# A change to a kernel

A Trainium2 kernel in raw Bass. Each change is traced through the code before it is run; then its result is given, and at the end why.

## The inputs

The reference program's inputs, by name, type and shape:

~~~text
x: float32 [4, 1024, 256]
ctx_768: float32 [4, 64, 192]
L0_xattn_Wq: float32 [256, 256]
L0_xattn_bq: float32 [256]
L0_xattn_Wk: float32 [192, 256]
L0_xattn_bk: float32 [256]
L0_xattn_Wv: float32 [192, 256]
L0_xattn_bv: float32 [256]
L0_ffn_Wg: float32 [8, 256]
L0_ffn_W1: float32 [8, 256, 1024]
L0_ffn_b1: float32 [8, 1024]
L0_ffn_W2: float32 [8, 1024, 256]
L0_ffn_b2: float32 [8, 256]
~~~

## The kernel

This version passes the check below. Parts that the changes do not touch are left out, as marked.

~~~python
from contextlib import ExitStack
import concourse.bass as bass
from concourse import mybir
P = 128
F32 = mybir.dt.float32
F32R = mybir.dt.float32r
BF16 = mybir.dt.bfloat16
I32 = mybir.dt.int32
ALU = mybir.AluOpType
ACT = mybir.ActivationFunctionType
AX = mybir.AxisListType
EPS = 1e-5
ROUNDER = 12582912.0
TOP_K = 2
CAP_RATIO = 1.05
def upto(value):
    return max(value, 0) if isinstance(value, int) else value
def xattn_moe(nc, x, ctx, Wq, bq, Wk, bk, Wv, bv, Wg, W1, b1, W2, b2, out):
    B, S, D = x.shape
    T = B * S
    KEYS, CD = ctx.shape[1:]
    E, _, H = W1.shape
    C = int(round(TOP_K * T * CAP_RATIO / E))
    TILES = T // P
    PAIRS = TILES // 2
    PB = PAIRS // B
    KD = D // P
    HC = H // P
    CR = CD - P
    ST = -(-C // P)
    UT = 3
    UE = ST // UT
    LAST = (C - (ST - 1) * P + 1) // 2 * 2
    SLOTS = ST * P
    UNITS = E * UE
    BODY = 2 * UE
    ROW = D + E
    NT = E * ST
    KG = KEYS + E
    CH = 8
    EARLY = TILES - CH
    assert TILES == 4 * CH
    CHOICES = TOP_K * E
    assert KD == 2 and PB == 4 and ST % UT == 0 and UE == 3 and KEYS == 64 and P < CD <= 2 * P and TILES % 2 == 0
    with ExitStack() as stack:
        def sb(name, shape, dt=F32):
            return stack.enter_context(nc.sbuf_tensor(name, shape, dt))
        def sem(name):
            return stack.enter_context(nc.semaphore(name))
        rows_dram = nc.dram_tensor("rows_scratch", (T + P, ROW), F32).ap()
        bank = [stack.enter_context(nc.psum_tensor(f"bank{i}", [P, 512], F32)) for i in range(8)]
        ps_xT, ps_score, ps_pT, ps_att = bank[0], bank[1], bank[2], bank[3:5]
        ps_prefix, ps_total, ps_table = bank[5], bank[6], bank[7]
        ps_up, ps_turn, ps_y = bank[0:3], bank[3:5], bank[5:8]
        ident = sb("ident", [P, P])
        zeros = sb("zeros", [P, ROW])
        b1_sb = sb("b1_sb", [E * HC, P])
        b1T = sb("b1T", [P, E * HC])
        slot_token = sb("slot_token", [P, NT], I32)
        unit_token = sb("unit_token", [P, BODY, UT], I32)
        w1_raw = sb("w1_raw", [P, KD, H])
        w2_raw = sb("w2_raw", [P, HC, D])
        w1_hi = [sb(f"w1_hi{i}", [P, KD, H], F32R) for i in range(2)]
        w1_lo = [sb(f"w1_lo{i}", [P, KD, H], F32R) for i in range(2)]
        w2_hi = [sb(f"w2_hi{i}", [P, HC, D], F32R) for i in range(2)]
        w2_lo = [sb(f"w2_lo{i}", [P, HC, D], F32R) for i in range(2)]
        b2_wide = sb("b2_wide", [P, 2, D])
        gathered = sb("gathered", [P, 3, UT, ROW])
        early = ExitStack()
        def tmp(name, shape, dt=F32):
            return early.enter_context(nc.sbuf_tensor(name, shape, dt))
        iota_slot = tmp("iota_slot", [P, P, CH], BF16)
        iota_tile = tmp("iota_tile", [P, NT, CH], BF16)
        tile_no = tmp("tile_no", [P, TILES], BF16)
        iota_e8 = tmp("iota_e8", [P, TILES, E])
        row1 = tmp("row1", [P, 1])
        trash = tmp("trash", [P, NT])
        before = tmp("before", [P, P], BF16)
        ones_bf = tmp("ones_bf", [P, P], BF16)
        ones = tmp("ones", [P, P])
        zeros_bf = tmp("zeros_bf", [P, 4 * NT], BF16)
        mean_w = tmp("mean_w", [P, P])
        minus_half = tmp("minus_half", [P, 2])
        scan_keep = tmp("scan_keep", [P, CHOICES * (TILES + 1)])
        wq_sb = tmp("wq_sb", [P, KD, D])
        wk_sb = tmp("wk_sb", [P, 2, D])
# ... lines 87 to 138 left out
        running = tmp("running", [P, CHOICES * (TILES + 1)])
        late_total = tmp("late_total", [P, CHOICES, CH + 1])
        place = tmp("place", [P, CHOICES, TILES])
        picked = tmp("picked", [P, CHOICES, TILES])
        count = tmp("count", [P, TOP_K, TILES])
        over = tmp("over", [P, TOP_K, TILES])
        slot = tmp("slot", [P, TOP_K, TILES])
        tile_f = tmp("tile_f", [P, TOP_K, TILES])
        slot_lo = tmp("slot_lo", [P, TOP_K, TILES], BF16)
        tile_of = tmp("tile_of", [P, TOP_K, TILES], BF16)
        slot_hot = tmp("slot_hot", [P, TOP_K, P, CH], BF16)
        tile_hot = tmp("tile_hot", [P, TOP_K, NT, CH], BF16)
        tokens_hot = tmp("tokens_hot", [P, TOP_K, 2, NT, CH], BF16)
        table = tmp("table", [P, TOP_K, 2, NT])
        table0 = tmp("table0", [P, TOP_K, NT])
        table1 = tmp("table1", [P, NT])
        table2 = tmp("table2", [P, NT])
        early.close()
        gate_of = sb("gate_of", [P, 3, UT])
        in_hi = [sb(f"in_hi{i}", [P, KD, UT * P], F32R) for i in range(2)]
        in_lo = [sb(f"in_lo{i}", [P, KD, UT * P], F32R) for i in range(2)]
        h_f32 = sb("h_f32", [P, 3, UT * P])
        h_hi = [sb(f"h_hi{i}", [P, HC, UT * P], F32R) for i in range(2)]
        h_lo = [sb(f"h_lo{i}", [P, HC, UT * P], F32R) for i in range(2)]
        y_sum = sb("y_sum", [P, UT, D])
        y_out = sb("y_out", [P, UT, D])
        ctx_in, wk_in, wq_in, wv_in = sem("ctx_in"), sem("wk_in"), sem("wq_in"), sem("wv_in")
        bq_in, b1_in, wg_in = sem("bq_in"), sem("b1_in"), sem("wg_in")
        consts = sem("consts")
        zeroed = sem("zeroed")
        filled = sem("filled")
        prep_pe = sem("prep_pe")
        ctxT_copied, ctxT_doubled, wqT_copied, key_made = sem("ctxT_copied"), sem("ctxT_doubled"), sem("wqT_copied"), sem("key_made")
        wg_centred, small_copied, bq_wide_made, bv_wide_made = sem("wg_centred"), sem("small_copied"), sem("bq_wide_made"), sem("bv_wide_made")
        a_copied, c_copied, a_centred = sem("a_copied"), sem("c_copied"), sem("a_centred")
        wvT_copied, vg_copied, values_zeroed, values_made = sem("wvT_copied"), sem("vg_copied"), sem("values_zeroed"), sem("values_made")
        pool_waits, act_waits, dve_waits, pe_waits = sem("pool_waits"), sem("act_waits"), sem("dve_waits"), sem("pe_waits")
# ... lines 176 to 180 left out
        probs_made, pT_made, pT_copied, att_made = sem("probs_made"), sem("pT_made"), sem("pT_copied"), sem("att_made")
        pinv_made, x1_made, stats2_made, mv2_made = sem("pinv_made"), sem("x1_made"), sem("stats2_made"), sem("mv2_made")
        var2_made, rstd2_made, shift2_made = sem("var2_made"), sem("rstd2_made"), sem("shift2_made")
        rows0_made, rows1_made = sem("rows0_made"), sem("rows1_made")
        x1_stored = [sem(f"x1_stored{i}") for i in range(2)]
        rows_stored = [sem(f"rows_stored{i}") for i in range(2)]
        gmax_made, gsub_made, gexp_made, gsum_made, ginv_made, gates_made, rows_gated = (
            sem("gmax_made"), sem("gsub_made"), sem("gexp_made"), sem("gsum_made"), sem("ginv_made"),
            sem("gates_made"), sem("rows_gated"))
        route = sem("route")
        counts_made = sem("counts_made")
        token_rows_made = sem("token_rows_made")
        tile_hot_made, hot_made, hot_free = sem("tile_hot_made"), sem("hot_made"), sem("hot_free")
        table_made, slots_ready = sem("table_made"), sem("slots_ready")
        w1_in, w2_in = sem("w1_in"), sem("w2_in")
        b2_in = [sem("b2_in0"), sem("b2_in1")]
        w1_hi_made, w1_lo_made, w2_hi_made, w2_lo_made = sem("w1_hi_made"), sem("w1_lo_made"), sem("w2_hi_made"), sem("w2_lo_made")
        rows_in = [sem(f"rows_in{i}") for i in range(3)]
        unit_token_made, gate_copied = sem("unit_token_made"), sem("gate_copied")
        turned, in_hi_made, in_lo_made = sem("turned"), sem("in_hi_made"), sem("in_lo_made")
        up_made, gelu_made, h_hi_made, h_lo_made = sem("up_made"), sem("gelu_made"), sem("h_hi_made"), sem("h_lo_made")
        down_made, y_summed, y_ready, y_added = sem("down_made"), sem("y_summed"), sem("y_ready"), sem("y_added")
        x_pairs = x.rearrange("b s d -> (b s) d").rearrange("(n t p) d -> n p t d", t=2, p=P)
        out_pairs = out[0:T, :].rearrange("(n t p) d -> n p t d", t=2, p=P)
        rows_batches = rows_dram[0:T, :].rearrange("(n t p) d -> n p t d", t=4, p=P)
        w1_view = W1.rearrange("e (k p) h -> e p k h", p=P)
        w2_view = W2.rearrange("e (c p) d -> e p c d", p=P)
        def one(view, i):
            if isinstance(i, int):
                return view[i]
            names = "abc"[:len(view.shape) - 1]
            return view[bass.ds(i, 1)].rearrange(f"o {' '.join(names)} -> (o {names[0]}) {' '.join(names[1:])}")
        def cols(ap, start, size):
            return ap[:, start:start + size] if isinstance(start, int) else ap[:, bass.ds(start, size)]
        def steps_of_part1(eng, step):
            for s in range(PB):
                step(0, s, [s - lag >= 0 for lag in range(5)])
            with eng.Fori(1, PAIRS // PB) as it:
                for j in range(PB):
                    step(it, j, [True] * 5)
            for s in range(PAIRS, PAIRS + PB):
                step(PAIRS // PB, s - PAIRS, [s - lag < PAIRS for lag in range(5)])
        def gates_due(it, j):
            return j % 2 == 1 and not (isinstance(it, int) and it == 0)
        def gate_batch(it, j):
            return 2 * it + (j - 3) // 2
        def steps_of_part3(eng, step):
            with eng.Fori(0, UNITS // BODY - 1) as it:
                for u in range(BODY):
                    step(it, u, False)
            for u in range(BODY):
                step(UNITS // BODY - 1, u, True)
        def scan_rows(buf):
            at = CHOICES * EARLY
            return ((buf[:, 0:at].rearrange("p (m t) -> p m t", m=CHOICES), EARLY),
                    (buf[:, at:at + CHOICES * (CH + 1)].rearrange("p (m t) -> p m t", m=CHOICES), CH + 1))
        def count_cols(ps, late):
            at = CHOICES * EARLY
            return ps[:, at:at + CHOICES * CH] if late else ps[:, 0:at]
        def tile_rows(u, j):
            return LAST if u % UE == UE - 1 and j == UT - 1 else P
        def unit_cols(u):
            return (UT - 1) * P + tile_rows(u, UT - 1)
        value_batches = ((), (0,), (1,), (2, 3))
        assert B == 4
# ... lines 246 to 248 left out
        def _(sp):
            def load_x(pair, ring):
                sp.dma_start(x_sb[:, ring, :, 0:D], one(x_pairs, pair)).then_inc(x_in[ring], 16)
            sp.dma_start(ctx_sb[:], ctx.rearrange("b k c -> (b k) c").rearrange("(n p) c -> p n c", p=P)).then_inc(ctx_in, 16)
            sp.dma_start(wk_sb[:, 0, 0:D], Wk[0:P, :]).then_inc(wk_in, 16)
            sp.dma_start(wk_sb[0:CR, 1, 0:D], Wk[P:CD, :]).then_inc(wk_in, 16)
            sp.dma_start(wq_sb[:], Wq.rearrange("(k p) h -> p k h", p=P)).then_inc(wq_in, 16)
            with nc.allow_non_contiguous_dma(reason="two columns of 128 biases"):
                sp.dma_start(bk_sb[:], bk.rearrange("(k p) -> p k", p=P)).then_inc(wk_in, 16)
                sp.dma_start(bq_sb[:], bq.rearrange("(k p) -> p k", p=P)).then_inc(bq_in, 16)
                sp.dma_start(bv_col[:], bv.rearrange("(k p) -> p k", p=P)).then_inc(wv_in, 16)
            sp.dma_start(wg_sb[:], Wg).then_inc(wg_in, 16)
            sp.dma_start(b1_sb[:], b1.rearrange("e (c p) -> (e c) p", p=P)).then_inc(b1_in, 16)
            load_x(0, 0)
            sp.dma_start(wv_sb[:, 0, 0:D], Wv[0:P, :]).then_inc(wv_in, 16)
            sp.dma_start(wv_sb[0:CR, 1, 0:D], Wv[P:CD, :]).then_inc(wv_in, 16)
            sp.dma_start(bv_sb[:, 0:D], bv.rearrange("(o d) -> o d", o=1).to_broadcast([P, D])).then_inc(wv_in, 16)
            sp.wait_ge(zeroed, 1)
            quarter = P // 4
            for i, stored in enumerate(x1_stored + rows_stored):
                sp.dma_start(rows_dram[T + i * quarter:T + (i + 1) * quarter, :], zeros[0:quarter, :]).then_inc(stored, 16)
            def load_w1(e):
                sp.dma_start(w1_raw[:], one(w1_view, e)).then_inc(w1_in, 16)
            def load_w2(e):
                sp.dma_start(w2_raw[:], one(w2_view, e)).then_inc(w2_in, 16)
            def load_b2(e, ring):
                sp.dma_start(b2_wide[:, ring], (b2[e:e + 1] if isinstance(e, int) else b2[bass.ds(e, 1)]).to_broadcast([P, D])).then_inc(b2_in[ring], 16)
            def step1(it, j, on):
                pair = 4 * it + j
                if on[0] and not (isinstance(it, int) and pair == 0):
                    sp.wait_ge(x1_made, upto(pair - 3))
                    load_x(pair, j)
                if on[4]:
                    sp.wait_ge(x1_made, pair - 3)
                    sp.dma_start(one(out_pairs, pair - 4), x1[:, j % 2, :, 0:D]).then_inc(x1_stored[j % 2], 16)
                if isinstance(it, int) and it == 0 and j == 3:
                    load_w1(0)
                    load_w2(0)
                    load_b2(0, 0)
            steps_of_part1(sp, step1)
            def step3(it, u, last):
                e = 2 * it + u // UE
                if last and u >= UE:
                    return
                if u % UE == 0:
                    sp.wait_ge(w1_hi_made, 4 * e + 4)
                    sp.wait_ge(w1_lo_made, 4 * e + 4)
                    load_w1(e + 1)
                    sp.wait_ge(w2_hi_made, 4 * e + 4)
                    sp.wait_ge(w2_lo_made, 4 * e + 4)
                    load_w2(e + 1)
                    sp.wait_ge(y_summed, UT * UE * e + UT)
                    load_b2(e + 1, (u // UE + 1) % 2)
            steps_of_part3(sp, step3)
            sp.wait_ge(y_added, 16 * (UT * UNITS + UT))
        @block.gpsimd
        def _(pool):
            n = 0
            def const(ins):
                nonlocal n
                n += 1
                ins.then_inc(consts, 1)
            small = dict(allow_small_or_imprecise_dtypes=True)
            pool.sem_inc(rows0_made, 1)
            pool.wait_ge(zeroed, 2)
            for start, stop in ((0, 48), (48, 96), (96, P)):
                pool.dma_start(out[T + start:T + stop, :], zeros[start:stop, 0:D]).then_inc(y_added, 16)
            const(pool.affine_select(out=ident[:], in_=ones[:], compare_op=ALU.is_equal, fill=0.0, base=0, pattern=[[-1, P]], channel_multiplier=1))
            const(pool.memset(minus_half[:], -0.5))
            const(pool.iota(iota_slot[:], [[1, P], [0, CH]], base=0, channel_multiplier=0, **small))
            const(pool.iota(iota_tile[:], [[1, NT], [0, CH]], base=0, channel_multiplier=0, **small))
            const(pool.iota(tile_no[:], [[1, TILES]], base=0, channel_multiplier=0, **small))
# ... lines 321 to 331 left out
            pool.memset(v_sb[:], 0.0).then_inc(values_zeroed, 1)
            const(pool.memset(gathered[:], 0.0))
            pool.wait_ge(consts, n)
            def step1(it, j, on):
                pair = 4 * it + j
                if on[0]:
                    r = j % 2
                    pool.wait_ge(mv1_made, pair + 1)
                    pool.wait_ge(score_scaled, upto(pair - 1))
                    pool.sem_inc(pool_waits, 1)
                    pool.tensor_scalar(var1[:, r], mv1[:, r, :, 1], 1.0, EPS, ALU.mult, ALU.add).then_inc(var1_made, 1)
                    pool.wait_ge(var1_made, pair + 1)
                    pool.tensor_tensor(rstd1[:, r], var1[:, r], minus_half[:], ALU.pow).then_inc(rstd1_made, 1)
                if on[3]:
                    r, ring = (j - 3) % 2, (j - 3) % 4
                    pool.wait_ge(mv2_made, pair - 2)
                    pool.wait_ge(rows1_made, upto(pair - 3))
                    pool.sem_inc(pool_waits, 1)
                    pool.tensor_scalar(var2[:, r], mv2[:, r, :, 1], 1.0, EPS, ALU.mult, ALU.add)
                    pool.tensor_scalar(nmean2[:, r], mv2[:, r, :, 0], -1.0, 0.0, ALU.mult, ALU.add).then_inc(var2_made, 1)
# ... lines 352 to 355 left out
                    pool.wait_ge(shift2_made, pair - 2)
                    pool.wait_ge(rows_stored[ring // 2], 16 * (it + (j - 3) // 4 + 1))
                    pool.sem_inc(pool_waits, 1)
                    pool.tensor_scalar(rows[:, ring, 0], x1[:, r, 0], rstd2[:, r, 0:1], shift2[:, r, 0:1], ALU.mult, ALU.add).then_inc(rows0_made, 1)
            steps_of_part1(pool, step1)
            def unit_tokens(it, u):
                unit, index = BODY * it + u, u % BODY
                pool.tensor_copy(unit_token[:, index], cols(slot_token, UT * unit, UT)).then_inc(unit_token_made, 1)
            def gather(it, u, j):
                ring, index, n_rows = u % 3, u % BODY, tile_rows(u, j)
                if j == 0:
                    pool.wait_ge(unit_token_made, BODY * it + u + 1)
                    pool.sem_inc(pool_waits, 1)
                pool.indirect_dma_start(
                    gathered[0:n_rows, ring, j, :], None, rows_dram[:, :],
                    bass.IndirectOffsetOnAxis(ap=unit_token[0:n_rows, index, j:j + 1], axis=0),
                ).then_inc(rows_in[ring], 16)
            for ring in range(2):
                pool.wait_ge(rows_stored[ring], 16 * (PAIRS // 4 + 1))
            for ring in range(2):
                pool.wait_ge(x1_stored[ring], 16 * (PAIRS // 2 + 1))
            pool.wait_ge(slots_ready, 1)
            for u in range(3):
                unit_tokens(0, u)
                for j in range(UT):
                    gather(0, u, j)
            def step3(it, u, last):
                unit = BODY * it + u
                more = not last or u + 3 < BODY
                if more:
                    pool.wait_ge(turned, unit + 1)
                    pool.wait_ge(gate_copied, unit + 1)
                    unit_tokens(it, u + 3)
                for j in range(UT):
                    if more:
                        gather(it, u + 3, j)
                    n_rows, tile = tile_rows(u, j), UT * unit + j
                    pool.wait_ge(y_ready, tile + UT + 1)
                    pool.wait_ge(y_added, 16 * (tile + UT))
                    pool.sem_inc(pool_waits, 1)
                    pool.indirect_dma_start(
                        out[:, :], bass.IndirectOffsetOnAxis(ap=unit_token[0:n_rows, u, j:j + 1], axis=0),
                        y_out[0:n_rows, j, :], None, compute_op=ALU.add,
                    ).then_inc(y_added, 16)
            steps_of_part3(pool, step3)
        @block.scalar
        def _(act):
            act.sem_inc(rows1_made, 1)
            act.wait_ge(ctxT_copied, 2)
            for n, part in ((0, P), (1, CR)):
                act.copy(ctxT_twice[0:part, n], ctxT[0:part, n, :].rearrange("p (b o k) -> p b o k", b=B, o=1).to_broadcast([part, B, 2, KEYS])).then_inc(ctxT_doubled, 1)
            def w1_high(e, par, b):
                w1h, raw = (a[:].rearrange("p k (b h) -> p (k b) h", b=2) for a in (w1_hi[par], w1_raw))
                act.copy(w1h[:, b], raw[:, b]).then_inc(w1_hi_made, 1)
            def w2_high(e, par, b):
                w2h, raw = (a[:].rearrange("p (b c) d -> p b (c d)", b=4) for a in (w2_hi[par], w2_raw))
                act.copy(w2h[:, b], raw[:, b]).then_inc(w2_hi_made, 1)
            def token_rows(chunk):
                for k in range(TOP_K):
                    act.wait_ge(tile_hot_made, 2 * chunk + k + 1)
                    act.wait_ge(hot_free, 2 * chunk + k + 1)
                    act.activation(tokens_hot[:, k, 0], tile_hot[:, k], ACT.Copy, scale=row1[:]).then_inc(token_rows_made, 1)
            def step1(it, j, on):
# ... lines 419 to 432 left out
                if on[4]:
                    r = j % 2
                    act.wait_ge(shift2_made, pair - 3)
                    act.wait_ge(rows_stored[j // 2], 16 * it)
                    act.sem_inc(act_waits, 1)
                    act.activation(rows[:, j, 1], x1[:, r, 1], ACT.Identity, scale=rstd2[:, r, 1:2], bias=shift2[:, r, 1:2]).then_inc(rows1_made, 1)
                if gates_due(it, j):
# ... lines 440 to 448 left out
                    ins.then_inc(probs_made, 1)
                if isinstance(it, int) and it == PAIRS // PB:
                    if j == 0:
                        act.wait_ge(w1_in, 16)
                        for b in range(4):
                            w1_high(0, 0, b)
                    if j == 1:
                        act.wait_ge(w2_in, 16)
                        for b in range(4):
                            w2_high(0, 0, b)
                    if j == 2:
                        token_rows(0)
                if gates_due(it, j):
                    act.wait_ge(rows_gated, gate_batch(it, j))
                    act.dma_start(one(rows_batches, gate_batch(it, j) - 1), rows[:, j - 1:j + 1].rearrange("p n t d -> p (n t) d")).then_inc(rows_stored[j // 2], 16)
            steps_of_part1(act, step1)
            for chunk in range(1, TILES // CH):
                token_rows(chunk)
            def input_high(it, u):
                unit, N = BODY * it + u, unit_cols(u)
                for k in range(KD):
                    act.wait_ge(turned, unit + 1)
                    act.wait_ge(up_made, upto(HC * (unit - 1) + 1))
                    act.copy(in_hi[u % 2][:, k, 0:N], ps_turn[k][:, 0:N]).then_inc(in_hi_made, 1)
            def gelu(it, u, c):
                unit, N = BODY * it + u, unit_cols(u)
                e, chunk = 2 * it + u // UE, HC * u + c
                n = HC * unit + c
                act.wait_ge(up_made, n + 2)
                act.wait_ge(h_lo_made, upto(n - 2))
                act.sem_inc(act_waits, 1)
                act.activation(h_f32[:, chunk % 3, 0:N], ps_up[chunk % 3][:, 0:N], ACT.Gelu, bias=cols(b1T, HC * e + c, 1)).then_inc(gelu_made, 1)
            act.wait_ge(small_copied, 3)
            input_high(0, 0)
            for c in range(HC):
                if c == HC // 2:
                    input_high(0, 1)
                gelu(0, 0, c)
            def scale(it, u, j):
                unit, m = BODY * it + u, tile_rows(u, j)
                act.wait_ge(y_added, 16 * (UT * unit + j + 1))
                act.wait_ge(y_summed, UT * (unit + 1) + j + 1)
                act.sem_inc(act_waits, 1)
                act.activation(y_out[0:m, j], y_sum[0:m, j], ACT.Copy, scale=gate_of[0:m, u % 3, j:j + 1]).then_inc(y_ready, 1)
            def step3(it, u, last):
                unit = BODY * it + u
                e, par = 2 * it + u // UE, (u // UE + 1) % 2
                for c in range(HC):
                    if not last or u + 1 < BODY:
                        gelu(it, u + 1, c)
                    if c % 2 == 1 and (not last or u < UE):
                        if u % UE == 0:
                            act.wait_ge(w1_in, 16 * (e + 2))
                            act.wait_ge(up_made, HC * unit + 1)
                            w1_high(e + 1, par, c // 2)
                        if u % UE == 1:
                            act.wait_ge(w2_in, 16 * (e + 2))
                            act.wait_ge(down_made, upto(UT * (unit - 1) + 1))
                            w2_high(e + 1, par, c // 2)
                    if c == 4:
                        scale(it, u, 0)
                    if c == 5 and (not last or u + 2 < BODY):
                        input_high(it, u + 2)
                    if c == 7:
                        scale(it, u, 1)
                scale(it, u, 2)
            steps_of_part3(act, step3)
        @block.vector
        def _(dve):
            for begun in (y_summed, y_ready):
                dve.sem_inc(begun, UT)
            dve.memset(zeros[:], 0.0).then_inc(zeroed, 1)
            dve.memset(ones[:], 1.0).then_inc(zeroed, 1)
            dve.memset(mean_w[:], 1.0 / D).then_inc(zeroed, 1)
            dve.memset(zeros_bf[:], 0.0).then_inc(zeroed, 1)
            dve.wait_ge(zeroed, 4)
            dve.wait_ge(prep_pe, 1)
# ... lines 526 to 528 left out
            for k in range(KD):
                dve.tensor_scalar(bq_wide[:, k, :], ones[:], bq_sb[:, k:k + 1], None, ALU.mult).then_inc(bq_wide_made, 1)
            dve.wait_ge(prep_pe, 2)
            dve.tensor_copy(wqT[:], bank[1][:].rearrange("p (k i) -> p k i", k=KD)).then_inc(wqT_copied, 1)
            dve.wait_ge(wg_in, 16)
            dve.tensor_reduce(wg_mean[:, 0:1], wg_sb[:], AX.X, ALU.add).then_inc(wg_centred, 1)
            dve.wait_ge(wg_centred, 1)
            dve.tensor_scalar(wg_mean[:, 1:2], wg_mean[:, 0:1], 1.0 / D, None, ALU.mult).then_inc(wg_centred, 1)
            dve.wait_ge(wg_centred, 2)
            dve.tensor_scalar(wg_mid[:], wg_sb[:], wg_mean[:, 1:2], None, ALU.subtract).then_inc(wg_centred, 1)
            dve.wait_ge(prep_pe, 3)
            dve.wait_ge(wk_in, 48)
            for k in range(KD):
                dve.tensor_scalar(keyT[:, k], bank[2][:, k * D:(k + 1) * D], bk_sb[:, k:k + 1], float(D) ** -0.5, ALU.add, ALU.mult).then_inc(key_made, 1)
            dve.wait_ge(prep_pe, 4)
            dve.tensor_copy(b1T[:], bank[0][:, 0:E * HC]).then_inc(small_copied, 1)
            g_ps = bank[0][:, E * HC:E * HC + KD * E]
            dve.tensor_copy(wgT[:], g_ps.rearrange("p (k e) -> p k e", k=KD)).then_inc(small_copied, 1)
            dve.tensor_copy(a_sb[:, :, :, KEYS:KG], g_ps.rearrange("p (k o e) -> p k o e", k=KD, o=1).to_broadcast([P, KD, B, E])).then_inc(small_copied, 1)
            dve.wait_ge(prep_pe, 5)
            dve.tensor_copy(a_raw[:], bank[5][:].rearrange("p (k i) -> p k i", k=KD)).then_inc(a_copied, 1)
# ... lines 550 to 558 left out
            for k in range(KD):
                dve.tensor_scalar(bv_wide[:, k, :], ones[:], bv_col[:, k:k + 1], None, ALU.mult).then_inc(bv_wide_made, 1)
            def value_gates():
                dve.wait_ge(prep_pe, 9)
                dve.tensor_copy(wv_sb[:, 0, D:ROW], bank[4][:, 0:E]).then_inc(vg_copied, 1)
                dve.tensor_copy(wv_sb[0:CR, 1, D:ROW], bank[4][0:CR, E:2 * E]).then_inc(vg_copied, 1)
                dve.tensor_copy(bv_sb[:, D:ROW], bank[4][:, 2 * E:3 * E]).then_inc(vg_copied, 1)
            def values(b):
                dve.wait_ge(prep_pe, 10 + b)
                dve.wait_ge(vg_copied, 3)
                dve.wait_ge(values_zeroed, 1)
                for t in range(2):
                    half = slice(t * KEYS, (t + 1) * KEYS)
                    dve.tensor_tensor(v_sb[half, b, t], bank[5 + b % 3][half, 0:ROW], bv_sb[half], ALU.add).then_inc(values_made, 1)
            n = 0
            def then(ins, meanwhile=lambda: None):
                nonlocal n
                n += 1
                ins.then_inc(route, 1)
                meanwhile()
                dve.wait_ge(route, n)
            def choose(k, t0, t1, meanwhile=lambda step: None):
                def wide(ap):
                    return ap.rearrange("p (t o) -> p t o", o=1).to_broadcast([P, t1 - t0, E])
                left = (gates, rest)[k][:, t0:t1]
                some = same[:, t0:t1]
                then(dve.tensor_reduce(best[:, k, t0:t1], left, AX.X, ALU.max), lambda: meanwhile(0))
                then(dve.tensor_tensor(some, left, wide(best[:, k, t0:t1]), ALU.is_equal), lambda: meanwhile(1))
                then(dve.tensor_tensor(some, some, iota_e8[:, t0:t1], ALU.mult), lambda: meanwhile(2))
                then(dve.tensor_reduce(choice[:, k, t0:t1], some, AX.X, ALU.min))
                then(dve.tensor_tensor(hot[:, k, t0:t1], iota_e8[:, t0:t1], wide(choice[:, k, t0:t1]), ALU.is_equal))
                if k == 0:
                    then(dve.scalar_tensor_tensor(out=rest[:, t0:t1], in0=hot[:, 0, t0:t1], scalar=-2.0, in1=gates[:, t0:t1], op0=ALU.mult, op1=ALU.add))
            def slots(t0, t1, meanwhile=lambda step: None):
                late = t0 > 0
                total, prefix = count_cols(ps_total, late), count_cols(ps_prefix, late)
# ... lines 595 to 611 left out
                then(dve.scalar_tensor_tensor(out=slot[:, 1, cut], in0=choice[:, 1, cut], scalar=float(SLOTS), in1=count[:, 1, cut], op0=ALU.mult, op1=ALU.subtract))
                dve.tensor_scalar(slot[:, 0, cut], slot[:, 0, cut], float(SLOTS * E), None, ALU.add)
                then(dve.tensor_scalar(slot[:, 1, cut], slot[:, 1, cut], float(SLOTS * E + C - 1), None, ALU.add))
                then(dve.tensor_scalar(tile_f[:, :, cut], slot[:, :, cut], -(P - 1) / 2.0, 1.0 / P, ALU.add, ALU.mult))
# ... lines 616 to 618 left out
            def of_chunk(row, chunk, size):
                return row[:, CH * chunk:CH * (chunk + 1)].rearrange("p (o n) -> p o n", o=1).to_broadcast([P, size, CH])
            def tile_ones(chunk, k):
                dve.wait_ge(hot_free, 2 * chunk + k + 1)
                dve.tensor_tensor(tile_hot[:, k], iota_tile[:], of_chunk(tile_of[:, k], chunk, NT), ALU.is_equal).then_inc(tile_hot_made, 1)
            def slot_ones(chunk, k):
                dve.tensor_tensor(slot_hot[:, k], iota_slot[:], of_chunk(slot_lo[:, k], chunk, P), ALU.is_equal)
            def tile_numbers(chunk, k):
                dve.wait_ge(tile_hot_made, 2 * chunk + k + 1)
                dve.tensor_tensor(tokens_hot[:, k, 1], tile_hot[:, k], of_chunk(tile_no, chunk, NT), ALU.mult).then_inc(hot_made, 1)
            def one_hots(chunk, k):
                tile_ones(chunk, k)
                slot_ones(chunk, k)
                tile_numbers(chunk, k)
            def step1(it, j, on):
# ... lines 634 to 659 left out
                if on[0]:
                    r, ring = j % 2, j % 4
                    dve.wait_ge(x_in[ring], 16 * (it + 1))
                    for t in range(2):
                        ins = dve.bn_stats(stat1[:, r, t], x_sb[:, ring, t, 0:D])
# ... lines 665 to 671 left out
                if on[1]:
                    r = (j - 1) % 2
                    dve.wait_ge(scores_read, pair)
                    dve.tensor_reduce(nmax[:, r], score[:, r], AX.X, ALU.max, negate=True).then_inc(score_scaled, 1)
                if gates_due(it, j):
                    r, batch = j // 2, gate_batch(it, j)
# ... lines 678 to 681 left out
                if on[0]:
                    r = j % 2
                    dve.wait_ge(stats1_made, pair + 1)
                    dve.wait_ge(var1_made, upto(pair - 1))
                    dve.sem_inc(dve_waits, 1)
                    for t in range(2):
                        ins = dve.bn_aggr(mv1[:, r, t], stat1[:, r, t])
                    ins.then_inc(mv1_made, 1)
                if gates_due(it, j):
                    r = j // 2
                    dve.wait_ge(gmax_made, batch)
                    dve.tensor_tensor(gsub[:, r], logits, gmax[:, r].rearrange("p (t o) -> p t o", o=1).to_broadcast([P, 4, E]), ALU.subtract).then_inc(gsub_made, 1)
                if on[3]:
                    r = (j - 3) % 2
                    dve.wait_ge(stats2_made, pair - 2)
                    dve.sem_inc(dve_waits, 1)
                    for t in range(2):
                        ins = dve.bn_aggr(mv2[:, r, t], stat2[:, r, t])
# ... lines 700 to 737 left out
            def w1_low(e, par, b):
                w1h, w1l, raw = (a[:].rearrange("p k (b h) -> p (k b) h", b=2) for a in (w1_hi[par], w1_lo[par], w1_raw))
                dve.wait_ge(w1_hi_made, 4 * e + b + 1)
                dve.tensor_tensor(w1l[:, b], raw[:, b], w1h[:, b].bitcast(F32), ALU.subtract).then_inc(w1_lo_made, 1)
            def w2_low(e, par, b):
                w2h, w2l, raw = (a[:].rearrange("p (b c) d -> p b (c d)", b=4) for a in (w2_hi[par], w2_lo[par], w2_raw))
                dve.wait_ge(w2_hi_made, 4 * e + b + 1)
                dve.tensor_tensor(w2l[:, b], raw[:, b], w2h[:, b].bitcast(F32), ALU.subtract).then_inc(w2_lo_made, 1)
            for b in range(4):
                w1_low(0, 0, b)
            dve.wait_ge(table_made, 1)
            then(dve.tensor_copy(table[:].rearrange("p k a c -> p (k a c)"), ps_table[:, 0:4 * NT]))
            then(dve.scalar_tensor_tensor(out=table0[:], in0=table[:, :, 1], scalar=float(P), in1=table[:, :, 0], op0=ALU.mult, op1=ALU.add))
            then(dve.scalar_tensor_tensor(out=table1[:], in0=table0[:, 0], scalar=0.0, in1=table0[:, 1], op0=ALU.is_equal, op1=ALU.mult))
            then(dve.tensor_tensor(table1[:], table1[:], table0[:, 0], ALU.add))
            then(dve.scalar_tensor_tensor(out=table2[:], in0=table1[:], scalar=0.0, in1=trash[:], op0=ALU.is_equal, op1=ALU.mult))
            dve.scalar_tensor_tensor(out=slot_token[:], in0=table1[:], scalar=-1.0, in1=table2[:], op0=ALU.add, op1=ALU.add).then_inc(slots_ready, 1)
            for b in range(4):
                w2_low(0, 0, b)
            def input_low(it, u):
                unit, N, ring = BODY * it + u, unit_cols(u), u % 3
                e = 2 * it + u // UE
                for k in range(KD):
                    dve.wait_ge(in_hi_made, KD * unit + k + 1)
                    dve.tensor_tensor(in_lo[u % 2][:, k, 0:N], ps_turn[k][:, 0:N], in_hi[u % 2][:, k, 0:N].bitcast(F32), ALU.subtract).then_inc(in_lo_made, 1)
                gate = gathered[:, ring, :, D + e:D + e + 1] if isinstance(e, int) else gathered[:, ring, :, bass.ds(D + e, 1)]
                dve.wait_ge(y_ready, upto(UT * (unit - 2) + 1))
                dve.tensor_copy(gate_of[:, ring], gate.rearrange("p j o -> p (j o)")).then_inc(gate_copied, 1)
            def hidden_high(it, u, c):
                unit, N, chunk = BODY * it + u, unit_cols(u), HC * u + c
                dve.wait_ge(gelu_made, HC * unit + c + 1)
                dve.tensor_copy(h_hi[u % 2][:, c, 0:N], h_f32[:, chunk % 3, 0:N]).then_inc(h_hi_made, 1)
            def hidden_low(it, u, c):
                unit, N, chunk = BODY * it + u, unit_cols(u), HC * u + c
                dve.wait_ge(h_hi_made, HC * unit + c + 1)
                dve.tensor_tensor(h_lo[u % 2][:, c, 0:N], h_f32[:, chunk % 3, 0:N], h_hi[u % 2][:, c, 0:N].bitcast(F32), ALU.subtract).then_inc(h_lo_made, 1)
            def add_bias(it, u, j):
                unit, par, m = BODY * it + u, (u // UE) % 2, tile_rows(u, j)
                tile = UT * unit + j
                if u % UE == 0 and j == 0:
                    dve.wait_ge(b2_in[par], 16 * (it + 1))
                dve.wait_ge(down_made, tile + 2)
                dve.wait_ge(y_ready, tile + 1)
                dve.tensor_tensor(y_sum[0:m, j], ps_y[j][0:m, 0:D], b2_wide[0:m, par], ALU.add).then_inc(y_summed, 1)
# ... lines 782 to 789 left out
            def step3(it, u, last):
                unit, e, par = BODY * it + u, 2 * it + u // UE, (u // UE + 1) % 2
                more = not last or u + 1 < BODY
                if more:
                    dve.wait_ge(down_made, upto(UT * unit + 1))
                for c in range(HC):
                    if more:
                        hidden_high(it, u + 1, c)
                        if c:
                            hidden_low(it, u + 1, c - 1)
                    if c % 2 == 1 and (not last or u < UE):
                        if u % UE == 0:
                            w1_low(e + 1, par, c // 2)
                        if u % UE == 1:
                            w2_low(e + 1, par, c // 2)
                    if c == 3:
                        add_bias(it, u, 0)
                    if c == 6:
                        add_bias(it, u, 1)
                        if not last or u + 2 < BODY:
                            input_low(it, u + 2)
                if more:
                    hidden_low(it, u + 1, HC - 1)
                add_bias(it, u, 2)
            steps_of_part3(dve, step3)
        @block.tensor
        def _(pe):
# ... lines 817 to 826 left out
            for i in range(KD):
                for h in range(KD):
                    ins = pe.transpose(bank[1][:, h * D + i * P:h * D + (i + 1) * P], wq_sb[:, i, h * P:(h + 1) * P], ident[:])
            ins.then_inc(prep_pe, 1)
            pe.wait_ge(wk_in, 48)
            pe.wait_ge(ctxT_copied, 2)
            for h in range(KD):
                to = bank[2][:, h * D:h * D + B * KEYS]
                pe.matmul(to, wk_sb[:, 0, h * P:(h + 1) * P], ctxT[:, 0, :], start=True, stop=False)
                ins = pe.matmul(to, wk_sb[0:CR, 1, h * P:(h + 1) * P], ctxT[0:CR, 1, :], start=False, stop=True)
            ins.then_inc(prep_pe, 1)
            pe.wait_ge(b1_in, 16)
            pe.wait_ge(wg_centred, 3)
            pe.transpose(bank[0][:, 0:E * HC], b1_sb[:], ident[0:E * HC, 0:E * HC])
            for k in range(KD):
                ins = pe.transpose(bank[0][:, E * HC + k * E:E * HC + (k + 1) * E], wg_mid[:, k * P:(k + 1) * P], ident[0:E, 0:E])
            ins.then_inc(prep_pe, 1)
            pe.wait_ge(wqT_copied, 1)
# ... lines 845 to 858 left out
            for h in range(KD):
                pe.transpose(bank[3][:, h * CD:h * CD + P], wv_sb[:, 0, h * P:(h + 1) * P], ident[:])
                ins = pe.transpose(bank[3][:, h * CD + P:(h + 1) * CD], wv_sb[0:CR, 1, h * P:(h + 1) * P], ident[0:CR, 0:CR])
            ins.then_inc(prep_pe, 1)
            def value_gates():
                pe.wait_ge(wvT_copied, 1)
                pe.wait_ge(bv_wide_made, KD)
                for h in range(KD):
                    pe.matmul(bank[4][:, 0:E], wvT[:, h, 0:P], wgT[:, h, :], start=(h == 0), stop=(h == KD - 1))
                for h in range(KD):
                    pe.matmul(bank[4][0:CR, E:2 * E], wvT[:, h, P:CD], wgT[:, h, :], start=(h == 0), stop=(h == KD - 1))
                for h in range(KD):
                    ins = pe.matmul(bank[4][:, 2 * E:3 * E], bv_wide[:, h, :], wgT[:, h, :], start=(h == 0), stop=(h == KD - 1))
                ins.then_inc(prep_pe, 1)
            def values(b):
                if b == 0:
                    pe.wait_ge(vg_copied, 3)
                    pe.wait_ge(ctxT_doubled, 2)
                    pe.wait_ge(c_copied, 1)
                    pe.wait_ge(a_centred, KD)
                if b == 3:
                    pe.wait_ge(values_made, 2)
                to = bank[5 + b % 3][:, 0:ROW]
                pe.matmul(to, ctxT_twice[:, 0, b].rearrange("p o k -> p (o k)"), wv_sb[:, 0, :], start=True, stop=False)
                pe.matmul(to, ctxT_twice[0:CR, 1, b].rearrange("p o k -> p (o k)"), wv_sb[0:CR, 1, :], start=False, stop=True).then_inc(prep_pe, 1)
            def step1(it, j, on):
                pair = 4 * it + j
# ... lines 886 to 897 left out
                if on[2]:
                    r = j % 2
                    pe.wait_ge(probs_made, upto(pair - 1))
                    pe.wait_ge(pT_copied, upto(pair - 2))
                    pe.sem_inc(pe_waits, 1)
                    pe.transpose(ps_pT[:, 0:P], prob[:, r].rearrange("p t k -> p (t k)"), ident[:]).then_inc(pT_made, 1)
                if on[0]:
                    pe.wait_ge(x_in[j % 4], 16 * (it + 1))
                    pe.wait_ge(xT_copied, pair)
                    for k in range(KD):
                        for t in range(2):
                            at = k * 2 * P + t * P
                            ins = pe.transpose(ps_xT[:, at:at + P], x_sb[:, j % 4, t, k * P:(k + 1) * P], ident[:])
                    ins.then_inc(xT_made, 1)
                    if isinstance(it, int) and it == 0 and j == 0:
                        value_gates()
                if on[2]:
                    r = j % 2
                    batch = it + (j - 2) // 4
                    v = v_sb[:, batch] if isinstance(batch, int) else v_sb[:, bass.ds(batch, 1)].rearrange("p o t d -> p (o t) d")
                    if j == 2:
                        pe.wait_ge(values_made, 2 if isinstance(it, int) else 2 * B)
                    pe.wait_ge(pT_copied, upto(pair - 1))
                    pe.wait_ge(x1_made, upto(pair - 2))
                    pe.sem_inc(pe_waits, 1)
                    for t in range(2):
                        ins = pe.matmul(ps_att[t][:, 0:ROW], pT[:, r, :], v[:, t], start=True, stop=True)
                    ins.then_inc(att_made, 1)
                if isinstance(it, int) and it == 0:
                    for b in value_batches[j]:
                        values(b)
            pe.wait_ge(small_copied, 3)
            steps_of_part1(pe, step1)
            def counts(t0, t1):
                late = t0 > 0
                pe.wait_ge(route, routed[late])
                for k in range(TOP_K):
                    half = slice(k * E * (t1 - t0), (k + 1) * E * (t1 - t0))
                    moving = hot[:, k, t0:t1].rearrange("p t e -> p e t")
                    pe.matmul(count_cols(ps_total, late)[:, half], ones_bf[:], moving, start=True, stop=True)
                    ins = pe.matmul(count_cols(ps_prefix, late)[:, half], before[:], moving, start=True, stop=True)
                ins.then_inc(counts_made, 1)
            def add_to_table(chunk, k):
                tokens = tokens_hot[:, k].rearrange("p a c n -> p n (a c)")
                pe.wait_ge(hot_made, 2 * chunk + k + 1)
                pe.wait_ge(token_rows_made, 2 * chunk + k + 1)
                for n in range(CH):
                    ins = pe.matmul(ps_table[:, 2 * k * NT:2 * (k + 1) * NT], slot_hot[:, k, :, n], tokens[:, n], start=False, stop=False, skip_group_check=True)
                ins.then_inc(hot_free, 1)
            counts(0, EARLY)
            pe.matmul(ps_table[:, 0:4 * NT], zeros_bf[:, 0:P], zeros_bf[:], start=True, stop=False, skip_group_check=True)
            for k in range(TOP_K):
                add_to_table(0, k)
            for k in range(TOP_K):
                add_to_table(1, k)
            counts(EARLY, TILES)
            for chunk in range(2, TILES // CH):
                for k in range(TOP_K):
                    add_to_table(chunk, k)
            pe.matmul(ps_table[:, 0:4 * NT], zeros_bf[:, 0:P], zeros_bf[:], start=False, stop=True, skip_group_check=True).then_inc(table_made, 1)
            def turn(it, u):
                unit, ring = BODY * it + u, u % 3
                pe.wait_ge(rows_in[ring], 16 * UT * (2 * it + u // 3 + 1))
                pe.wait_ge(in_lo_made, KD * unit)
                for k in range(KD):
                    for j in range(UT):
                        m = tile_rows(u, j)
                        ins = pe.transpose(ps_turn[k][:, j * P:j * P + m], gathered[0:m, ring, j, k * P:(k + 1) * P], ident[0:m, 0:m])
                ins.then_inc(turned, 1)
            def up(it, u, c):
                unit, N, e, par = BODY * it + u, unit_cols(u), 2 * it + u // UE, (u // UE) % 2
                if u % UE == 0 and c == 0:
                    pe.wait_ge(w1_hi_made, 4 * e + 4)
                    pe.wait_ge(w1_lo_made, 4 * e + 4)
                chunk, cut = HC * u + c, slice(c * P, (c + 1) * P)
                to = ps_up[chunk % 3][:, 0:N]
                pe.wait_ge(gelu_made, upto(HC * unit + c - 2))
                for k in range(KD):
                    hi, lo = in_hi[u % 2][:, k, 0:N], in_lo[u % 2][:, k, 0:N]
                    if c == 0:
                        pe.wait_ge(in_hi_made, KD * unit + k + 1)
# ... lines 979 to 984 left out
            def down(it, u, part):
                unit, e, par = BODY * it + u, 2 * it + u // UE, (u // UE) % 2
                if u % UE == 0 and part == 0:
                    pe.wait_ge(w2_hi_made, 4 * e + 4)
                    pe.wait_ge(w2_lo_made, 4 * e + 4)
                for q in range(UT * part, UT * (part + 1)):
                    j, c = q // HC, q % HC
                    m = tile_rows(u, j)
                    to = ps_y[j][0:m, 0:D]
                    if c == 0:
                        pe.wait_ge(y_summed, UT * unit + j + 1)
                    if j == 0:
                        pe.wait_ge(h_lo_made, HC * unit + c + 1)
                    hi, lo = (h[u % 2][:, c, j * P:j * P + m] for h in (h_hi, h_lo))
                    pe.matmul(to, hi, w2_hi[par][:, c, :], start=(c == 0), stop=False)
                    pe.matmul(to, hi, w2_lo[par][:, c, :], start=False, stop=False)
                    ins = pe.matmul(to, lo, w2_hi[par][:, c, :], start=False, stop=(c == HC - 1))
                    if c == HC - 1:
                        ins.then_inc(down_made, 1)
            turn(0, 0)
            for c in range(HC):
                if c == HC // 2:
                    turn(0, 1)
                up(0, 0, c)
            def step3(it, u, last):
                for c in range(HC):
                    if not last or u + 1 < BODY:
                        up(it, u + 1, c)
                    if c == HC // 2 and (not last or u + 2 < BODY):
                        turn(it, u + 2)
                    down(it, u, c)
            steps_of_part3(pe, step3)
_INS = ["x", "ctx_768", "L0_xattn_Wq", "L0_xattn_bq", "L0_xattn_Wk", "L0_xattn_bk", "L0_xattn_Wv", "L0_xattn_bv",
        "L0_ffn_Wg", "L0_ffn_W1", "L0_ffn_b1", "L0_ffn_W2", "L0_ffn_b2"]
def kernel(**inputs):
    import numpy as _np
    import concourse.bacc as _bacc
    from concourse import mybir as _mybir
# ... lines 1023 to 1025 left out
    for name in _INS:
        a = _np.ascontiguousarray(inputs[name])
        arrays[f"in_{name}_dram"] = a
        args.append(nc.dram_tensor(f"in_{name}_dram", a.shape, _mybir.dt.from_np(a.dtype), kind="ExternalInput").ap())
    B, S, D = inputs["x"].shape
    args.append(nc.dram_tensor("out_0_dram", (B * S + P, D), _mybir.dt.float32, kind="ExternalOutput").ap())
# ... lines 1032 to 1035 left out
~~~

## The check

Each version is built for the chip and then run in the instruction-level simulator with its race detector on. The run must end, and the outputs must be finite and agree with the reference within bounds. A version can fail by a data race, a semaphore race, a deadlock, NaN or inf, wrong values, a read of memory that it has not written, or a refusal by the build. The simulator fills memory that was never written with NaN and refuses most reads of bytes that still belong to an earlier tile.

## Change 1, to the kernel above

~~~diff
--- before.py
+++ after.py
@@ -154,6 +154,7 @@
         table1 = tmp("table1", [P, NT])
         table2 = tmp("table2", [P, NT])
         early.close()
+        trash_gelu = sb("trash_gelu", [P, 1])
         gate_of = sb("gate_of", [P, 3, UT])
         in_hi = [sb(f"in_hi{i}", [P, KD, UT * P], F32R) for i in range(2)]
         in_lo = [sb(f"in_lo{i}", [P, KD, UT * P], F32R) for i in range(2)]
@@ -196,6 +197,8 @@
         b2_in = [sem("b2_in0"), sem("b2_in1")]
         w1_hi_made, w1_lo_made, w2_hi_made, w2_lo_made = sem("w1_hi_made"), sem("w1_lo_made"), sem("w2_hi_made"), sem("w2_lo_made")
         rows_in = [sem(f"rows_in{i}") for i in range(3)]
+        first_in = [sem(f"first_in{i}") for i in range(UT)]
+        gelu_loaded = sem("gelu_loaded")
         unit_token_made, gate_copied = sem("unit_token_made"), sem("gate_copied")
         turned, in_hi_made, in_lo_made = sem("turned"), sem("in_hi_made"), sem("in_lo_made")
         up_made, gelu_made, h_hi_made, h_lo_made = sem("up_made"), sem("gelu_made"), sem("h_hi_made"), sem("h_lo_made")
@@ -299,6 +302,7 @@
                     load_w2(e + 1)
                     sp.wait_ge(y_summed, UT * UE * e + UT)
                     load_b2(e + 1, (u // UE + 1) % 2)
+            sp.wait_ge(rows_in[1], 16 * UT)
             steps_of_part3(sp, step3)
             sp.wait_ge(y_added, 16 * (UT * UNITS + UT))
         @block.gpsimd
@@ -376,9 +380,14 @@
                 pool.wait_ge(x1_stored[ring], 16 * (PAIRS // 2 + 1))
             pool.wait_ge(slots_ready, 1)
             for u in range(3):
+                for j in range(UT):
+                    n_rows = tile_rows(u, j)
+                    pool.indirect_dma_start(
+                        gathered[0:n_rows, u, j, :], None, rows_dram[:, :],
+                        bass.IndirectOffsetOnAxis(ap=slot_token[0:n_rows, UT * u + j:UT * u + j + 1], axis=0),
+                    ).then_inc(rows_in[u] if u else first_in[j], 16)
+            for u in range(3):
                 unit_tokens(0, u)
-                for j in range(UT):
-                    gather(0, u, j)
             def step3(it, u, last):
                 unit = BODY * it + u
                 more = not last or u + 3 < BODY
@@ -464,6 +473,8 @@
             steps_of_part1(act, step1)
             for chunk in range(1, TILES // CH):
                 token_rows(chunk)
+            act.wait_ge(small_copied, 3)
+            act.activation(trash_gelu[:], b1T[:, 0:1], ACT.Gelu).then_inc(gelu_loaded, 1)
             def input_high(it, u):
                 unit, N = BODY * it + u, unit_cols(u)
                 for k in range(KD):
@@ -478,7 +489,6 @@
                 act.wait_ge(h_lo_made, upto(n - 2))
                 act.sem_inc(act_waits, 1)
                 act.activation(h_f32[:, chunk % 3, 0:N], ps_up[chunk % 3][:, 0:N], ACT.Gelu, bias=cols(b1T, HC * e + c, 1)).then_inc(gelu_made, 1)
-            act.wait_ge(small_copied, 3)
             input_high(0, 0)
             for c in range(HC):
                 if c == HC // 2:
@@ -1001,7 +1011,15 @@
                     ins = pe.matmul(to, lo, w2_hi[par][:, c, :], start=False, stop=(c == HC - 1))
                     if c == HC - 1:
                         ins.then_inc(down_made, 1)
-            turn(0, 0)
+            pe.wait_ge(table_made, 1)
+            for _ in range(18):
+                pe.matmul(bank[0][:], zeros_bf[:, 0:P], zeros_bf[:, 0:P].rearrange("p (o n) -> p o n", o=1).to_broadcast([P, 4, P]), start=True, stop=True)
+            for j in range(UT):
+                pe.wait_ge(first_in[j], 16)
+                for k in range(KD):
+                    ins = pe.transpose(ps_turn[k][:, j * P:(j + 1) * P], gathered[:, 0, j, k * P:(k + 1) * P], ident[:])
+            ins.then_inc(turned, 1)
+            pe.sem_inc(rows_in[0], 16 * UT)
             for c in range(HC):
                 if c == HC // 2:
                     turn(0, 1)
~~~

### Trace

1. The hunks in order.
 - Buffers: `trash_gelu` [P,1] F32 (4 bytes per partition) is allocated right after `early.close()`, ahead of `gate_of`.
 - Semaphores: `first_in[0..2]` and `gelu_loaded` are new.
 - SP: `sp.wait_ge(rows_in[1], 16 * UT)` before part 3.
 - Pool: the nine first gathers index by `slot_token`; unit 0 signals `first_in[j]`, units 1 and 2 signal `rows_in[u]`. The three `unit_tokens` copies follow.
 - ACT: the `small_copied` wait moves up, and a Gelu of `b1T[:, 0:1]` writes `trash_gelu` after the last `token_rows`.
 - PE: `turn(0, 0)` becomes a `table_made` wait, 18 matmuls into bank 0, transposes into banks 3 and 4 behind `first_in[j]`, and `pe.sem_inc(rows_in[0], 48)`.

2. SP wait. `rows_in[1]` reaches 48 from the three unit-1 gathers, which need `slots_ready` and the stored rows. The loads of expert 0 are queued at it=0, j=3, well before it. The next increment of `rows_in[1]` is the unit-4 gather, behind Pool's `turned` wait for unit 1 (value 2), and PE's `turn(0, 1)` itself waits for 48. The wait can only be met by the intended three, and no cycle forms.

3. Pool indices. Does a gather read `slot_token` before it is written? `pool.wait_ge(slots_ready, 1)` stands ahead, and DVE attaches that increment to the write of the whole tile. Rows: u=0 and u=1 give 128 for every j; u=2, j=2 gives `LAST`. `gathered` was zeroed under `pool.wait_ge(consts, n)`, and the row stores are awaited on the lines above.

4. The removed `gather` calls carried `pool.wait_ge(unit_token_made, ...)` for u=0..2. Can the scatter of unit 0 read `unit_token` before its copy lands? In the first `step3`, `more` is true, so `gather(0, 3, 0)` runs first and waits for `unit_token_made` 4. That covers the copies of units 0 to 3, and the scatter comes after it. In the last trip, u=3 to 5 were covered when their gathers were issued.

5. Count on `rows_in[0]`. PE adds 48 itself. For u=3, it=0, `turn` waits for 16*3*(0+1+1)=96: 48 from PE plus 48 from the unit-3 gathers. For u=6, it=0 it waits for 144, three more gathers. PE's increment precedes its own wait, and 96 needs every one of the increments. The order between the two sources therefore does not matter.

6. First transposes. `first_in[j]` has one DMA of 16 each, so 16 means that j has landed; the Trainium skill's DMA page says that only the full 16 means all data landed. Output columns j*128 to j*128+127 in banks 3 and 4 match `turn` for m=128. The single `turned` increment is on the last transpose, and matmuls complete in program order.

7. The 18 matmuls. `zeros_bf` is BF16 [P, 4*NT]; the moving operand is [P,4,P], 512 columns, filling one bank. Bank 0 was `ps_xT`; `table_made` follows routing of all tiles, which depends on the gates of the last pair, so its copies are finished (the exact copy wait is left out). `up(0, 0, 0)` is later on the same queue.

8. `zeros_bf` is an early buffer. Who overwrites it? `in_hi`, `in_lo`, `h_f32` and their neighbours lie there later. `in_hi` is written behind `turned`, and the remaining buffers behind `in_hi`, `up` or `down` progress. PE's dummy matmuls precede the first `turned` increment, so their reads are done.

9. Now `trash_gelu`. `early` is closed before it is allocated, and it is the first later `sb`, so on a stack allocator it takes the start of the freed region. The first early buffer is `iota_slot` [P, P, CH] BF16, 2048 bytes per partition. `trash_gelu` thus covers the elements of slot 0, n=0 and n=1. In the old layout `gate_of` stood there, written only by DVE itself in `input_low`, after its `in_hi_made` waits.

10. Who reads `iota_slot` last? `slot_ones(chunk, k)` on DVE: `dve.tensor_tensor(slot_hot[:, k], iota_slot[:], ...)`, for chunk 3, k=1 (`TILES == 4 * CH`). It carries no increment; the next instruction, `tile_numbers`, increments `hot_made`.

11. What does ACT know when it issues the Gelu? Its last `token_rows(3)`, k=1, waits for `tile_hot_made` 8 and `hot_free` 8. `tile_hot_made` 8 comes from `tile_ones(3, 1)`, which `one_hots` issues before `slot_ones(3, 1)`. The DVE consumer of `hot_free` uses the same number: `tile_ones(3, 1)` also waits for 8, so 8 is reached from earlier table additions and cannot include chunk 3, k=1. `small_copied` 3 dates from the preparation phase.

12. Does another wait close it? ACT waits on neither `hot_made` 8, `table_made` nor `slots_ready` before the Gelu. The first wait that would cover the read is `turned` in `input_high(0, 0)`, one instruction later in the queue. In the old code every ACT write into this region stood behind that wait. Here, ACT may finish its scaled copy and write 4 bytes on all partitions while DVE still reads `iota_slot`.

13. Could the left-out DVE lines order chunk 3 differently? The calls of `one_hots` are in lines not printed; the helper itself gives `tile_ones`, `slot_ones`, `tile_numbers`, and nothing printed reverses that. The Trainium skill's architecture page says that engines run in parallel and synchronize only through semaphores, so nearness in time gives no order. Both orders of the last two accesses are allowed.

14. Other points on the Gelu: `b1T` is written under `small_copied`; scale and bias defaults are legal; `gelu_loaded` has no waiter and harms nothing. The growth of 4 bytes, or a small pad, shifts the later buffers only.

15. Weighing. Counts, gather order and the PE head all close. One access does not: the ACT write of `trash_gelu` over `iota_slot` against DVE's `slot_ones(3, 1)`. The values might survive if the write lands late, but the accesses have no order, which a race detector should report first. The forecast is a data race; the doubt left is the unprinted call order and the exact placement by the allocator.

Verdict before the run: it fails with a data race (chance of passing: 12 in 100).

### Result

The version failed with a data race.

~~~text
RaceCondition: Single-core race (core 0)
WRITE(trash_gelu) without proper synchronization with prior op READ(iota_slot) which is DVE instruction #384, but this WRITE is only synchronized with DVE instructions through #383.
Prior Instruction I-2869 : DVE TensorTensor out=[dt.bfloat16@slot_hot_set+1024:[[2048, 128], [1, 1024]]] in=[dt.bfloat16@iota_slot_set:[[1024, 128], [1, 1024]], dt.bfloat16@slot_lo_set+56:[[64, 128], [0, 128], [1, 8]]] op=AluOpType.is_equal 
Current Instruction I-1198 : ACT Activation wait:S[small_copied]>=3 out=[dt.float32@trash_gelu_set:[[1, 128], [1, 1]]] in=[dt.float32@b1T_set:[[64, 128], [1, 1]], 0, 1, 0] func=ActivationFunctionType.Gelu  update:S[gelu_loaded]++1
~~~

## Trying a fix

Steps 9 to 12 found this: the message's ACT write of `trash_gelu` overlays `iota_slot`, still read by DVE #384, `slot_ones(3, 1)`; ACT knows only #383. It needs `hot_made` 8, the count PE already trusts for `slot_hot`; waiting there needs no space.

~~~diff
--- before.py
+++ after.py
@@ -475,4 +475,5 @@
                 token_rows(chunk)
             act.wait_ge(small_copied, 3)
+            act.wait_ge(hot_made, 2 * TILES // CH)
             act.activation(trash_gelu[:], b1T[:, 0:1], ACT.Gelu).then_inc(gelu_loaded, 1)
             def input_high(it, u):
~~~

`2 * TILES // CH` is 8, reached only by `tile_numbers(3, 1)`, which follows `slot_ones(3, 1)` on DVE. No cycle forms: every `token_rows` that the earlier table additions need stands ahead of the wait on ACT. The layout is unchanged. The remaining risk is a second fault hidden by the first, in the dummy matmuls' use of bank 0 or the two sources of `rows_in[0]`; both counts close on paper, so passing is likely. Chance of passing: 88 in 100.

The patched version stopped with an error in the simulator.

~~~text
RuntimeError: Attempt to update semaphore #184 rows_in0 in software dma but it must start at 0 and instead its value is 48
~~~

### A second try, on top of the first

The first fault is gone and one that it hid now shows. The failing gather waits for `gate_copied` 1, which needs `in_hi_made` from ACT, behind the Gelu on its queue; the Gelu thus ran without the race. The new message refuses the first software DMA on `rows_in0`, which holds 48. Change 1 moved unit 0's gathers to `first_in`, so that DMA is unit 3's, behind `turned`, and `pe.sem_inc(rows_in[0], 16 * UT)` has likely run by then. Step 5 checked only the sum. The Trainium skill's DMA page wants a semaphore at 0 at its first DMA use. A repair drops the increment and lowers the ring 0 thresholds in `turn` by 48: 48 for unit 3, 96 for unit 6. `rows_in[1]` and `rows_in[2]` keep theirs.

~~~diff
--- before.py
+++ after.py
@@ -969,5 +969,5 @@
             def turn(it, u):
                 unit, ring = BODY * it + u, u % 3
-                pe.wait_ge(rows_in[ring], 16 * UT * (2 * it + u // 3 + 1))
+                pe.wait_ge(rows_in[ring], 16 * UT * (2 * it + u // 3 + min(ring, 1)))
                 pe.wait_ge(in_lo_made, KD * unit)
                 for k in range(KD):
@@ -1021,5 +1021,4 @@
                     ins = pe.transpose(ps_turn[k][:, j * P:(j + 1) * P], gathered[:, 0, j, k * P:(k + 1) * P], ident[:])
             ins.then_inc(turned, 1)
-            pe.sem_inc(rows_in[0], 16 * UT)
             for c in range(HC):
                 if c == HC // 2:
~~~

`rows_in[0]` now receives only gathers, from 0. `turn` is never called with u=0, so its smallest ring 0 count is 48 at u=3; u=6 waits for 96, and each later trip adds 96, two units' gathers. The gathers of the following ring 0 unit stand behind `turned`, so no wait can be filled early. The risk left is a use of `rows_in[0]` in a left-out line, or a further fault later in part 3; neither seems likely. Chance of passing: 90 in 100.

The patched version passed the check.

The run confirms that both faults are gone together; the patched version was not run on a chip. The patch cures both. The Gelu gives up its overlap with DVE's last one-hots; allocating `trash_gelu` ahead of `early = ExitStack()` would need no wait but space of its own. PE's preset of `rows_in[0]` is dropped. The first try's "both counts close on paper" was not enough: the sum closed, but the semaphore may not start at 48. That `hot_made` 8 follows `slot_ones(3, 1)` rests on calls of `one_hots` in left-out lines; the pass without the race bears it out.

## Why change 1 failed

Memory reused after `early.close()` may be written only when the old buffer's last uses are ordered before the write; between engines that takes a wait. The rule comes from the first message. Without the change, the first ACT write into reused bytes is `in_hi`, behind `turned`, which follows `slots_ready`.

On a chip an early write could replace the slot-0 numbers for n=0 and n=1 and spoil that one-hot. Not run.

The second rule is the one that the second message enforces and the second try cites: a software DMA's semaphore is 0 at its first DMA use. Before the change unit 0's own gathers were the first to increment `rows_in[0]`; no engine preset it.

The trace in hindsight. The forecast was right, by the true cause. Steps 9 to 12 decided it: shared bytes, a last read without an increment, and ACT's waits stopping one DVE instruction short. The message settles the doubts of steps 13 and 15: `slot_ones(3, 1)` directly follows the last DVE instruction that ACT had waited for, and `trash_gelu` does lie on `iota_slot`.

The trace missed the second fault. Step 5 added the counts rightly, but "The order between the two sources therefore does not matter" is false: the semaphore has to be 0 when its first DMA starts. So is step 15's claim that the PE head closes and that only one access does not.

Step 11 is false in "8 is reached from earlier table additions". Only 7 additions precede that of chunk 3, k=1 (2 for each of three chunks, plus one), so at least one increment must come from lines left out. Its conclusion stands, because that addition needs `hot_made` 8, which follows `tile_ones(3, 1)`.

Step 7 rested partly on a left-out copy wait, as it said; the patched version passed with the 18 matmuls in place.

To carry over. When a new buffer is allocated after an early stack is closed, find the old buffer at those bytes and check that the new write is ordered after its last uses, counting an increment only for work up to the instruction that carries it. When an engine increments a software DMA's semaphore ahead of its first DMA, check that it is 0 at that DMA, not only the sum.
